# A change to a kernel

A Trainium2 kernel in raw Bass for eight cores. Each change is traced through the code before it is run; then its result is given, and at the end why.

## The inputs

From the reference program:

~~~python
kernel_name = 'mk_prb_d1_jaxref_1024_5dbbf7'
~~~

The reference program's inputs, by name, type and shape, before any split over the cores:

~~~text
L0_attn_x: float32 [32, 2048, 1024]
L0_attn_w_in: float32 [3072, 1024]
L0_attn_w_out: float32 [1024, 1024]
L0_ffn_weight_q: int8 [1024, 1024]
L0_ffn_weight_scale: float32 [1024]
L0_ffn_bias: float32 [1024]
~~~

## The kernel

This version passes the check below. Parts that the changes do not touch are left out, as marked.

~~~python
import numpy as np
import ml_dtypes
import concourse.bass as bass
import concourse.mybir as mybir
from concourse.bass_utils import run_bass_kernel_spmd
from contextlib import ExitStack
F32 = mybir.dt.float32
BF16 = mybir.dt.bfloat16
I8 = mybir.dt.int8
U32 = mybir.dt.uint32
ALU = mybir.AluOpType
AF = mybir.ActivationFunctionType
AX = mybir.AxisListType.X
BF = ml_dtypes.bfloat16
H = 16
E = 1024
TOK = 512
NCORES = 8
SEQ = 2048
SLOPES = [2.0 ** (-(h + 1) * 8.0 / H) for h in range(H)]
MAGIC = 12582912.0
SCALE = 0.125
NE = 7
CENTER = 32.0
NPB = 5
PAIR2 = 3
NXR = 3
ENGS = ("sync", "tensor", "vector", "scalar", "gpsimd")
SEM_OF = {"tensor": "T", "vector": "V", "scalar": "S", "gpsimd": "G"}
TILES = [4, 0, 1, 2, 3]
STEPS = 5
SLOTS = 8
PV_BEAT = {0: 4, 1: 4, 2: 5, 3: 5, 4: 6}
PV_BEAT_ODD = {0: 4, 1: 4, 2: 5, 3: 5, 4: 5}
PER_BLOCK = STEPS * SLOTS
PLAN = [
# ... lines 37 to 46 left out
    [("V", 0, 1), ("V", 0, 2), ("V", 0, 3), None, None],
    [None, ("K", 2, 0), ("Q", 2, 0), ("V", 1, 0), None],
    [None, ("K", 3, 0), ("Q", 3, 0), ("V", 1, 1), None],
    [("V", 1, 2), ("K", 4, 0), ("Q", 4, 0), ("V", 1, 3), None],
    [None, ("K", 5, 0), ("Q", 5, 0), None, None],
    [None, ("K", 6, 0), None, ("Q", 6, 0), None],
    [None, ("K", 7, 0), ("Q", 7, 0), None, None],
    PLAN[7],
]
XN_LOAD = {(0, 0): 0, (1, 0): 1, (2, 0): 2, (3, 0): 3}
XN_STAT = {(1, 1): 0, (2, 1): 1, (3, 1): 2, (4, 1): 3}
XN_NORM = {(1, 2): 0, (2, 2): 1, (3, 2): 2, (4, 2): 3}
XN_AMAX = {(1, 4): 0, (2, 4): 1, (3, 4): 2, (4, 4): 3}
XN_TURN_DMA = (5, 4)
XN_SCALES = (5, 0)
XR_LOAD_OWN = {(5, 0): 0, (7, 0): 1, (7, 3): 2}
XQ_MAKE_OWN = {(7, 1): 0}
XQ_TURN_OWN = {(7, 3): 0}
XR_LOAD = {(3, 3): 3}
XQ_MAKE = {(0, 2): 1, (1, 3): 2, (4, 2): 3}
XB_MAKE = {(0, 1): 0, (2, 3): 1, (4, 3): 2, (5, 2): 3}
XQ_TURN = {(0, 4): 1, (3, 2): 2, (4, 4): 3}
FROWS_AT = (2, 0)
LAST_SLOT = [("FO", 0, 0), ("FO", 0, 1), ("FO", 1, 0), ("FO", 1, 1), ("FO", 2, 0)]
END_PLAN = {(0, 0): ("F", 2, 1), (0, 2): ("F", 3, 0), (0, 3): ("F", 3, 1), (0, 4): ("P", 0, 0),
            (1, 0): ("P", 0, 1), (1, 1): ("P", 1, 0), (1, 2): ("P", 1, 1), (1, 3): ("P", 2, 0),
            (1, 4): ("P", 2, 1), (2, 0): ("P", 3, 0), (2, 1): ("P", 3, 1)}
LAST_LOAD = {(0, 1): 0, (0, 2): 1, (5, 0): 2, (6, 3): 3}
LAST_MAKE = {(4, 4): 0, (5, 3): 1, (6, 4): 2, (7, 2): 3}
LAST_TURN = {(5, 2): 0, (6, 3): 1, (7, 2): 2, (7, 4): 3}
LAST_BIAS = {(5, 2): 0, (6, 1): 1, (7, 1): 2}
END_BIAS = (0, 0)
FIRST_NORM = {(1, 0): 0, (1, 1): 1, (1, 2): 2, (1, 3): 3}
FIRST_TURN = {(1, 4): 0, (2, 0): 1, (2, 1): 2, (2, 2): 3}
FIRST_WEIGHTS = {(2, 4): (8, 9, 10, 11, 12, 13, 14, 15)}
FIRST_MEAN = {(2, 0): 0, (2, 1): 1, (2, 2): 2, (2, 3): 3}
FIRST_AMAX = {(0, 1): 0, (0, 2): 1, (0, 3): 2, (0, 4): 3}
FIRST_SCALES = (1, 0)
SECOND_LOAD = {(0, 3): 0, (0, 4): 1, (1, 0): 2, (1, 1): 3}
SECOND_STAT = {(1, 4): 0, (2, 1): 1, (2, 4): 2, (3, 2): 3}
SECOND_NORM = {(2, 0): 0, (2, 2): 1, (3, 0): 2, (3, 3): 3}
SECOND_AMAX = {(2, 2): 0, (2, 4): 1, (3, 2): 2, (3, 4): 3}
SECOND_TURN = (4, 1)
STORE_STEP = 2
def _split3(x):
    out = []
    rest = np.asarray(x, np.float64)
    for _ in range(3):
        part = rest.astype(np.float32).astype(BF)
        out.append(part)
        rest = rest - part.astype(np.float64)
    return out
def _host_constants():
    c = {}
    c["ident"] = np.eye(128, dtype=BF)
    jj = np.arange(128)[None, :]
    pp = np.arange(128)[:, None]
    tri = np.zeros((128, 256), BF)
    tri[:, 0:128] = np.where(jj > pp, 0.0, 1.0).astype(BF)
# ... lines 106 to 109 left out
    for h in range(2 * PAIR2):
        s8 = 8.0 * SLOPES[h]
        keys = _split3(-s8 * (pos + CENTER + 256.0))
        for slot in range(2):
            sign = 1.0 if slot == 0 else -1.0
            off = _split3(np.full(512, sign * s8 * 256.0))
            rows = [np.full(512, s8).astype(BF)] + keys + off
            for r in range(NE):
                er[h % 2, r, slot, h // 2] = rows[r]
    c["erows"] = er.reshape(2, NE, 2 * PAIR2 * 512)
    kb = np.zeros((128, H - 2 * PAIR2, 8), np.float32)
# ... lines 121 to 127 left out
    for v, (qrow, sign) in enumerate([(np.zeros(512, BF), 1.0), (q, -1.0), (q, 1.0)]):
        rows = [qrow] + [one] * 3 + [(one * BF(sign)).astype(BF)] * 3
        for r in range(NE):
            fr[v, r, :] = rows[r][None, :]
    c["frows"] = fr.reshape(3, NE, 1024)
    return c
class Prog:
    def __init__(self, sem_names):
        self.ops = {e: [] for e in ENGS}
        self.cnt = {s: 0 for s in sem_names}
    def op(self, eng, fn, waits=(), inc=True):
        sem = SEM_OF[eng] if inc else None
        self.ops[eng].append((fn, list(waits), sem, 1))
        if sem is None:
            return None
        self.cnt[sem] += 1
        return (sem, self.cnt[sem])
    def dma(self, eng, dst, src, sem, waits=()):
        self.ops[eng].append((lambda e, d=dst, s=src: e.dma_start(out=d, in_=s), list(waits), sem, 16))
        self.cnt[sem] += 16
        return (sem, self.cnt[sem])
    def turn(self, dst, src, sem, waits=()):
        self.ops["sync"].append((lambda e, d=dst, s=src: e.dma_start_transpose(d, s), list(waits), sem, 16))
        self.cnt[sem] += 16
        return (sem, self.cnt[sem])
    def emit(self, block, sems):
        for eng_name in ENGS:
            ops_list = self.ops[eng_name]
            deco = {"sync": block.sync, "tensor": block.tensor, "vector": block.vector,
                    "scalar": block.scalar, "gpsimd": block.gpsimd}[eng_name]
            def body(eng, ops_list=ops_list):
                seen = {}
                for fn, waits, sem, amt in ops_list:
                    for (s, v) in waits:
                        if v > seen.get(s, 0):
                            eng.wait_ge(sems[s], v)
                            seen[s] = v
                    inst = fn(eng)
                    if sem is not None:
                        inst.then_inc(sems[sem], amt)
            deco(body)
def build_nc(n_seq=4, n_blk=4):
    nc = bass.Bass("TRN2", target_bir_lowering=False)
    NT = n_seq * n_blk
    def dram(name, shape, dt, kind="ExternalInput"):
        return nc.dram_tensor(name, shape, dt, kind=kind).ap()
    xh = dram("x", [NT * TOK, E], F32)
    outh = dram("out", [NT * TOK, E], F32, "ExternalOutput")
    w2h = dram("w2", [16, 128, 1024], F32)
    wvh = dram("wv", [2, 128, 4096], F32)
# ... lines 178 to 187 left out
    with ExitStack() as ctx:
        def sb(name, shape, dt):
            return ctx.enter_context(nc.sbuf_tensor(name, shape, dt))
        wv_sb = sb("wv_sb", [128, 2 * 8 * 512], BF16)
        wout_sb = sb("wout_sb", [128, 8 * 1024], BF16)
        wq_sb = sb("wq_sb", [128, 8 * 1024], BF16)
# ... lines 194 to 197 left out
        tri_sb = sb("tri_sb", [128, 256], BF16)
        xpre = [sb(f"xpre{i}", [128, 1024], F32) for i in range(2)]
        xn = [sb(f"xn{i}", [128, 1024], BF16) for i in range(4)]
        xres = [sb(f"xres{i}", [128, 1024], F32) for i in range(3)]
        xqt = sb("xqt", [128, 512], F32)
        xq = sb("xq", [128, 1024], BF16)
        xqfm = [sb(f"xqfm{i}", [128, 1024], BF16) for i in range(2)]
        xnfm = [sb(f"xnfm{i}", [128, 8 * 512], BF16) for i in range(2)]
        qa = sb("qa", [128, 4 * 512], BF16)
        qb = sb("qb", [128, 4 * 512], BF16)
# ... lines 208 to 214 left out
        ofm = [sb(f"ofm{i}", [128, 8 * 512], BF16) for i in range(2)]
        rbuf = sb("r", [128, 512], F32)
        ubuf = [sb(f"u{i}", [128, 512], F32) for i in range(4)]
        small = sb("small", [128, 126], F32)
        small_at = 0
        def cut(n, w):
            nonlocal small_at
            o = small_at
            small_at += n * w
            return [small[:, o + i * w:o + (i + 1) * w] for i in range(n)]
        stbn = cut(4, 12)
        mv = cut(4, 2)
        veps = cut(4, 1)
        negm = cut(3, 4)
        rstd = cut(3, 4)
        amx = cut(2, 4)
        xs = cut(3, 4)
        rxs = cut(1, 4)[0]
        alpha = cut(3, 4)
        mhalf = cut(1, 1)[0]
        nmr = cut(1, 4)[0]
        def ps(name, cols):
            return ctx.enter_context(nc.psum_tensor(name, [128, cols], F32))
        sc = [ps(f"sc{i}", 1024) for i in range(2)]
        oa = ps("oa", 512)
        ob = ps("ob", 512)
        dn = [ps(f"dn{i}", 512) for i in range(2)]
        dma_sems = (["TN", "TQ0", "TQ1", "C", "CK", "CI", "CW", "CB", "XS2", "XS3", "WV0", "WV1", "WO", "WQ", "EA", "EB", "FA", "FB"]
                    + [f"W{i}" for i in range(4)] + [f"WB{i}" for i in range(16)] + [f"WG{i}" for i in range(4)] + [f"WS{i}" for i in range(4)]
                    + [f"XP{i}" for i in range(2)] + [f"XR{i}" for i in range(NXR)]
                    + [f"ST{i}" for i in range(8)])
        sem_names = ["T", "V", "S", "G"] + dma_sems
        sems = {s: ctx.enter_context(nc.semaphore(s)) for s in sem_names}
        P = Prog(sem_names)
        def kslot(h, slot, c0, w):
            t = ka if h % 2 == 0 else kb
            o = (slot * PAIR2 + h // 2) * 512 + c0
            return t[:, o:o + w]
        def k2slot(p, slot):
            o = (slot * (8 - PAIR2) + p - PAIR2) * 512
            return k2[:, o:o + 512]
        def q2tile(p):
            return q2[:, 512 * (p % 2):512 * (p % 2) + 512]
        def qtile(h, buf, c0, w):
            t = qa if h % 2 == 0 else qb
            return t[:, buf * 512 + c0:buf * 512 + c0 + w]
        def vlhs(h, slot, tc):
            o = ((slot * 4 + tc) * 8 + h // 2) * 192
            return vst[:, o:o + 128] if h % 2 == 0 else vst[:, o + 64:o + 192]
        def vdst(slot, tc, half):
            o = ((slot * 4 + tc) * 8 + half * 4) * 192
            v = vst[:, o:o + 768].rearrange("p (a h d) -> p a h d", a=4, h=3)
            return v[:, :, 0:3:2, :]
        def rows_of(t, tc):
            r = t * TOK + tc * 128
            return slice(r, r + 128)
        dn_free = [[], []]
        dn_next = 0
        sc_free = [[], []]
        o_free = []
        p_free = [[] for _ in range(NPB)]
        r_free = []
        u_free = [[] for _ in range(8)]
        wqk_free = [[] for _ in range(4)]
        wb_free = [[], []]
        wqk_ready = {}
        w2bf_done = {}
        k_done = {}
        q_done = {}
        v_done = {}
        k_seen = {}
        q_seen = {}
        v_seen = {}
        f_ready = {}
        ofm_done = {}
        ofm_free = [[], []]
        xnfm_ready = {}
        xnfm_free = [[], []]
        xpre_ready = {}
        xpre_free = [[], []]
        xn_ready = {}
        xn_free = [[] for _ in range(4)]
        xres_ready = {}
        xres_free = [[] for _ in range(NXR)]
        xb_ready = {}
        xq_ready = {}
        xq_free = []
        xqt_free = []
        xqfm_ready = {}
        xqfm_free = [[], []]
        stats = {}
        u_ready = {}
        sc_done = {}
# ... lines 308 to 312 left out
        after = []
        last_adds = []
        def xsrc(t, tc):
            if tc < 2 or t > 1:
                return xpre[tc % 2]
            return xres[tc - 2 + t]
        ci_tok = P.dma("sync", ident_sb[:, :], identh, "CI")
        for tc in range(4):
            xpre_ready[(0, tc)] = P.dma("sync", xsrc(0, tc)[:, :], xh[rows_of(0, tc), :],
                                        f"XP{tc}" if tc < 2 else f"XS{tc}")
        z = []
        for t_, r0, r1 in [(ka, 64, 128), (kb, 0, 64)]:
            z.append(P.op("scalar", lambda e, a=t_, r0=r0, r1=r1: e.memzero(a[r0:r1, :])))
        for t_, r0, r1 in [(qa, 64, 128), (qb, 0, 64)]:
            z.append(P.op("scalar", lambda e, a=t_, r0=r0, r1=r1: e.memzero(a[r0:r1, :])))
        e_tok = [P.dma("sync", ka[64:64 + NE, :], erowh[0], "EA", waits=[z[0]]),
                 P.dma("sync", kb[0:NE, :], erowh[1], "EB", waits=[z[1]])]
        def load_frows(buf, variant, waits):
            a = P.dma("sync", qa[64:64 + NE, buf * 512:buf * 512 + 1024], frowh[variant], "FA", waits=waits)
            b = P.dma("sync", qb[0:NE, buf * 512:buf * 512 + 1024], frowh[variant], "FB")
            return [a, b]
        f_odd = load_frows(2, 2, [z[2], z[3]])
        f_even = load_frows(0, 0, f_odd)
        for buf in range(2):
            f_ready[buf] = f_even
            f_ready[2 + buf] = f_odd
        c_tok = P.dma("sync", tri_sb[:, :], trih, "C")
        kb_tok = P.dma("sync", kbias_sb[:, :], kbiash, "CK")
        late_c = {}
        def load_late_constants():
            late_c["wsb"] = P.dma("sync", wsb_sb[:, :], wsbh, "CW")
            late_c["biasb"] = P.dma("sync", biasb_sb[:, :], biasbh, "CB")
        QK = [(k, p) for p in range(8) for k in ("K", "Q")]
        def fc_of(seq):
            kind, p = QK[seq % 16]
            return 8 + p if kind == "K" else p
        def wtile(seq):
            if seq < 16:
                t_ = wq_sb if seq < 8 else wout_sb
                return t_[:, 1024 * (seq % 8):1024 * (seq % 8) + 1024]
            return wqk[seq % 4][:, :]
        def load_first(seq, waits=()):
            wqk_ready[seq] = P.dma("gpsimd", wtile(seq), w2h[fc_of(seq)], f"WB{seq}", waits=waits)
        def load_wqk(seq):
            if not 16 <= seq < 16 * NT:
                return
            i = seq % 4
            if seq < 32:
                waits = wqk_free[i] + ([w2bf_done[seq - 4]] if seq >= 20 else [])
                wqk_ready[seq] = P.dma("gpsimd", wqk[i][:, :], w2h[fc_of(seq)], f"WG{i}", waits=waits)
            else:
                waits = list(wqk_free[i])
                if seq < 48:
                    waits += [w2bf_done[seq - 16], w2bf_done[28 + i]]
                wqk_ready[seq] = P.dma("sync", wqk[i][:, :], w2bf[fc_of(seq)], f"W{i}", waits=waits)
        def store_wqk(seq):
            if 16 <= seq < 32:
                w2bf_done[seq] = P.dma("sync", w2bf[fc_of(seq)], wqk[seq % 4][:, :], f"WS{seq % 4}",
                                       waits=[wqk_ready[seq]])
# ... lines 372 to 377 left out
        def load_wv0():
            wv_tok.append(P.dma("gpsimd", wv_sb[:, 0:4096], wvh[0], "WV0"))
        def set_ones():
            vones = vst[:, :].rearrange("p (a c) -> p a c", c=192)[:, :, 64:128]
            ones_tok.append(P.op("gpsimd", lambda e: e.memset(vones, 1.0)))
        def load_wv1():
            wv_tok.append(P.dma("gpsimd", wv_sb[:, 4096:8192], wvh[1], "WV1"))
        def load_wq():
            late_w["wq"] = P.dma("gpsimd", wq_sb[:, :], wqh, "WQ", waits=wb_free[0] + xnfm_ready[1])
        def load_wout():
            late_w["wout"] = P.dma("gpsimd", wout_sb[:, :], wouth, "WO", waits=wb_free[1] + xnfm_ready[1])
        def xn_load(t, tc):
            if (t, tc) not in xpre_ready:
                i = tc % 2
                if t == 1 and tc >= 2:
                    sem, free = f"XR{tc - 1}", xres_free[tc - 1]
                else:
                    sem, free = f"XP{i}", xpre_free[i]
                xpre_ready[(t, tc)] = P.dma("sync", xsrc(t, tc)[:, :], xh[rows_of(t, tc), :], sem, waits=free)
        def xn_stat(t, tc):
            i, g = tc % 4, t % 3
            x = xsrc(t, tc)
            P.op("vector", lambda e: e.bn_stats(out=stbn[i][:, 0:6], in_=x[:, 0:512]),
                 waits=[xpre_ready[(t, tc)]], inc=False)
            v = P.op("vector", lambda e: e.bn_stats(out=stbn[i][:, 6:12], in_=x[:, 512:1024]))
            v = P.op("vector", lambda e: e.bn_aggr(out=mv[i][:, :], in_=stbn[i][:, :]), waits=[v])
            n = P.op("gpsimd", lambda e: e.tensor_scalar(
                out=negm[g][:, tc:tc + 1], in0=mv[i][:, 0:1], scalar1=-1.0, scalar2=0.0,
                op0=ALU.mult, op1=ALU.add), waits=[v])
            d = P.op("gpsimd", lambda e: e.tensor_scalar(
                out=x[:, :], in0=x[:, :], scalar1=negm[g][:, tc:tc + 1], scalar2=1.0,
                op0=ALU.add, op1=ALU.mult), waits=[n])
            stats[("d", t, tc)] = d
            ve = P.op("gpsimd", lambda e: e.tensor_scalar(
                out=veps[i][:, :], in0=mv[i][:, 1:2], scalar1=1e-5, scalar2=1.0,
                op0=ALU.add, op1=ALU.mult))
            stats[("rstd", t, tc)] = P.op("gpsimd", lambda e: e.tensor_tensor(
                out=rstd[g][:, tc:tc + 1], in0=veps[i][:, :], in1=mhalf[:, :], op=ALU.pow),
                waits=[ve, g_half])
        def xn_first(tc):
            x = xsrc(0, tc)
            P.op("vector", lambda e: e.bn_stats(out=stbn[tc][:, 0:6], in_=x[:, 0:512]),
                 waits=[xpre_ready[(0, tc)]], inc=False)
            v = P.op("vector", lambda e: e.bn_stats(out=stbn[tc][:, 6:12], in_=x[:, 512:1024]))
            v = P.op("vector", lambda e: e.bn_aggr(out=mv[tc][:, :], in_=stbn[tc][:, :]), waits=[v])
            ve = P.op("gpsimd", lambda e: e.tensor_scalar(
                out=veps[tc][:, :], in0=mv[tc][:, 1:2], scalar1=1e-5, scalar2=1.0,
                op0=ALU.add, op1=ALU.mult), waits=[v])
            n = P.op("gpsimd", lambda e: e.tensor_scalar(
                out=negm[0][:, tc:tc + 1], in0=mv[tc][:, 0:1], scalar1=-1.0, scalar2=0.0,
                op0=ALU.mult, op1=ALU.add))
            r = P.op("gpsimd", lambda e: e.tensor_tensor(
                out=rstd[0][:, tc:tc + 1], in0=veps[tc][:, :], in1=mhalf[:, :], op=ALU.pow),
                waits=[ve, g_half])
            m = P.op("gpsimd", lambda e: e.tensor_tensor(
                out=nmr[:, tc:tc + 1], in0=negm[0][:, tc:tc + 1], in1=rstd[0][:, tc:tc + 1], op=ALU.mult),
                waits=[n, r])
            stats[("n", tc)] = n
            stats[("rstd", 0, tc)] = r
            xn_ready[(0, tc)] = P.op("scalar", lambda e: e.activation(
                out=xn[tc][:, :], in_=x[:, :], func=AF.Identity, bias=nmr[:, tc:tc + 1],
                scale=rstd[0][:, tc:tc + 1]), waits=[m])
        def xn_less_mean(tc):
            x = xsrc(0, tc)
            stats[("d", 0, tc)] = P.op("gpsimd", lambda e: e.tensor_scalar(
                out=x[:, :], in0=x[:, :], scalar1=negm[0][:, tc:tc + 1], scalar2=1.0,
                op0=ALU.add, op1=ALU.mult), waits=[stats[("n", tc)], xn_ready[(0, tc)]])
        def xn_norm(t, tc):
            i, g = tc % 4, t % 3
            x = xsrc(t, tc)
            tok = P.op("gpsimd", lambda e: e.tensor_scalar(
                out=xn[tc][:, :], in0=x[:, :], scalar1=rstd[g][:, tc:tc + 1], scalar2=1.0,
                op0=ALU.mult, op1=ALU.mult),
                waits=[stats[("rstd", t, tc)], stats[("d", t, tc)]] + xn_free[tc])
            xn_ready[(t, tc)] = tok
        def xn_amax(t, tc):
            i, g = tc % 4, t % 3
            x = xsrc(t, tc)
            tok = P.op("vector", lambda e: e.tensor_reduce(
                out=amx[t % 2][:, tc:tc + 1], in_=x[:, :], axis=AX, op=ALU.max,
                apply_absolute_value=True), waits=[stats[("d", t, tc)]])
            if t <= 1 and tc >= 2:
                xres_free[tc - 2 + t][:] = [tok, xn_ready[(t, tc)]]
            else:
                xpre_free[tc % 2][:] = [tok, xn_ready[(t, tc)]]
            stats[("amx", t, tc)] = tok
        def xn_scales(t):
            g = t % 3
            v = P.op("vector", lambda e: e.tensor_tensor(
                out=rxs[:, :], in0=amx[t % 2][:, :], in1=rstd[g][:, :], op=ALU.mult),
                waits=[stats[("rstd", t, 3)], stats[("amx", t, 3)]])
            v = P.op("vector", lambda e: e.tensor_scalar(
                out=xs[g][:, :], in0=rxs[:, :], scalar1=1e-6, scalar2=1.0 / 127.0,
                op0=ALU.max, op1=ALU.mult), waits=[v])
            v = P.op("vector", lambda e: e.reciprocal(out=rxs[:, :], in_=xs[g][:, :]), waits=[v])
            v = P.op("vector", lambda e: e.tensor_tensor(
                out=alpha[g][:, :], in0=rxs[:, :], in1=rstd[g][:, :], op=ALU.mult), waits=[v])
            stats[("alpha", t)] = v
        def turn(src, ready):
            nonlocal dn_next
            b = dn_next % 2
            dn_next += 1
            bank = dn[b][:, :].bitcast(BF16)
            tok = None
            for ec in range(8):
                tok = P.op("tensor", lambda e, ec=ec: e.transpose(
                    bank[:, 128 * ec:128 * (ec + 1)], src[:, 128 * ec:128 * (ec + 1)], ident_sb[:, :]),
                    waits=(ready + [ci_tok] + dn_free[b]) if ec == 0 else (), inc=(ec == 7))
            return b, bank, tok
        def xn_turn_dma(t):
            for tc in range(4):
                dst = xnfm[t % 2][:, :].rearrange("p (a b) -> p a b", b=512)[:, :, 128 * tc:128 * (tc + 1)]
                tok = P.turn(dst, xn[tc][:, :], "TN", [xn_ready[(t, tc)]] + xnfm_free[t % 2])
            for tc in range(4):
                xn_free[tc] = [tok]
            xnfm_ready[t] = [tok]
        def xn_turn(t, tc):
            b, bank, tok = turn(xn[tc], [xn_ready[(t, tc)]])
            xn_free[tc] = [tok]
            def evac():
                dst = xnfm[t % 2][:, :].rearrange("p (a b) -> p a b", b=512)[:, :, 128 * tc:128 * (tc + 1)]
                src = bank.rearrange("p (a b) -> p a b", a=8)
                if tc == 3:
                    s = P.op("scalar", lambda e: e.copy(out=dst, in_=src), waits=[tok])
                else:
                    s = P.op("vector", lambda e: e.tensor_copy(out=dst, in_=src), waits=[tok])
                dn_free[b] = [s]
                xnfm_ready.setdefault(t, []).append(s)
            after.append(evac)
        def xres_of(t, tc):
            if t == NT - 1 and tc < 2:
                return xpre[tc], xpre_free[tc], f"XP{tc}"
            i = (4 * t + (tc - 2 if t == NT - 1 else tc)) % NXR
            return xres[i], xres_free[i], f"XR{i}"
        def xr_load(t, tc):
            buf, free, sem = xres_of(t, tc)
            xres_ready[(t, tc)] = P.dma("sync", buf[:, :], xh[rows_of(t, tc), :], sem, waits=free)
        def xq_make(t, tc):
            buf, g = xres_of(t, tc)[0], t % 3
            for hf in range(2):
                cols = slice(512 * hf, 512 * hf + 512)
                a = P.op("gpsimd", lambda e, cols=cols: e.tensor_scalar(
                    out=xqt[:, :], in0=buf[:, cols], scalar1=negm[g][:, tc:tc + 1],
                    scalar2=alpha[g][:, tc:tc + 1], op0=ALU.add, op1=ALU.mult),
                    waits=[xres_ready[(t, tc)], stats[("alpha", t)]] + xqt_free)
                v = P.op("gpsimd", lambda e: e.tensor_scalar(
                    out=xqt[:, :], in0=xqt[:, :], scalar1=1.0, scalar2=MAGIC,
                    op0=ALU.mult, op1=ALU.add), waits=[a])
                v = P.op("gpsimd", lambda e, cols=cols: e.tensor_scalar(
                    out=xq[:, cols], in0=xqt[:, :], scalar1=1.0, scalar2=-MAGIC,
                    op0=ALU.mult, op1=ALU.add), waits=[v] + xq_free)
                xqt_free[:] = [v]
            xq_ready[(t, tc)] = v
            stats[("taken", t, tc)] = a
        def xq_bias(t, tc):
            buf = xres_of(t, tc)[0]
            for q in range(4):
                cols = slice(256 * q, 256 * q + 256)
                xb_ready[(t, tc)] = P.op("gpsimd", lambda e, cols=cols: e.tensor_tensor(
                    out=buf[:, cols], in0=buf[:, cols], in1=biasb_sb[:, cols], op=ALU.add),
                    waits=[late_c["biasb"], stats[("taken", t, tc)]])
        def xq_turn(t, tc):
            dst = xqfm[tc % 2][:, :].rearrange("p (a b) -> p a b", a=8)
            tok = P.turn(dst, xq[:, :], f"TQ{tc % 2}", [xq_ready[(t, tc)]] + xqfm_free[tc % 2])
            xq_free[:] = [tok]
            xqfm_ready[(t, tc)] = tok
        def group(n, lhs, rhs, waits):
            nonlocal dn_next
            b = dn_next % 2
            dn_next += 1
            tok = None
            for k in range(n):
                tok = P.op("tensor", lambda e, k=k: e.matmul(
                    out=dn[b][:, :], lhsT=lhs(k), rhs=rhs(k), start=(k == 0), stop=(k == n - 1)),
                    waits=(waits + dn_free[b]) if k == 0 else (), inc=(k == n - 1))
            return b, tok
        def group_kq(kind, t, p):
            seq = 16 * t + QK.index((kind, p))
            w = wtile(seq)
            b, tok = group(8, lambda k: w[:, 128 * k:128 * (k + 1)],
                           lambda k: xnfm[t % 2][:, 512 * k:512 * (k + 1)],
                           [wqk_ready[seq]] + xnfm_ready[t])
            if seq >= 16:
                wqk_free[seq % 4] = [tok]
            else:
                wb_free[seq // 8] = [tok]
            xnfm_free[t % 2] = [tok]
            if seq + 4 >= 32:
                load_wqk(seq + 4)
            def evac():
                if 20 <= seq + 4 < 32:
                    load_wqk(seq + 4)
                if p >= PAIR2:
                    if kind == "K":
                        dst, old = k2slot(p, t % 2), k_seen.get((t % 2, p), [])
                    else:
                        dst, old = q2tile(p), q_seen.get(("q2", p % 2), [])
                    v = P.op("vector", lambda e: e.tensor_copy(out=dst, in_=dn[b][:, :]), waits=[tok] + old)
                    dn_free[b] = [v]
                    (k_done if kind == "K" else q_done)[(t, p)] = [v]
                    return
                if kind == "K":
                    o = ((t % 2) * PAIR2 + p) * 512
                    da, db = ka[0:64, o:o + 512], kb[64:128, o:o + 512]
                    old = k_seen.get((t % 2, p), [])
                else:
                    buf = 2 * (t % 2) + p % 2
                    da, db = qa[0:64, buf * 512:buf * 512 + 512], qb[64:128, buf * 512:buf * 512 + 512]
                    old = q_seen.get(buf, [])
                s = P.op("scalar", lambda e: e.copy(out=da, in_=dn[b][0:64, :]), waits=[tok] + old)
                v = P.op("vector", lambda e: e.tensor_copy(out=db, in_=dn[b][64:128, :]), waits=[tok] + old)
                dn_free[b] = [s, v]
                (k_done if kind == "K" else q_done)[(t, p)] = [s, v]
            after.append(evac)
        def group_v(t, half, tc):
            b, tok = group(8, lambda k: xnfm[t % 2][:, 512 * k + 128 * tc:512 * k + 128 * (tc + 1)],
                           lambda k: wv_sb[:, 4096 * half + 512 * k:4096 * half + 512 * (k + 1)],
                           [wv_tok[half]] + xnfm_ready[t])
            xnfm_free[t % 2] = [tok]
            def evac():
                old = v_seen.get((t % 2, half), [])
                s2 = P.op("scalar", lambda e: e.copy(
                    out=vdst(t % 2, tc, half), in_=dn[b][:, :].rearrange("p (a h d) -> p a h d", a=4, h=2)),
                    waits=[tok] + old)
                dn_free[b] = [s2]
                v_done[(t, half)] = s2
            after.append(evac)
        def u_of(t, tc, half):
            i = 2 * tc + half
            if t == NT - 1 and tc >= 2:
                return i, xn[i - 4][:, :].bitcast(F32)
            return i % 4, ubuf[i % 4][:, :]
        def group_f(t, tc, half):
            b, tok = group(8, lambda k: xqfm[tc % 2][:, 128 * k:128 * (k + 1)],
                           lambda k: wq_sb[:, 1024 * k + 512 * half:1024 * k + 512 * (half + 1)],
                           [xqfm_ready[(t, tc)], late_w["wq"]])
            xqfm_free[tc % 2] = [tok]
            ui, u = u_of(t, tc, half)
            g = t % 3
            cols = slice(512 * half, 512 * half + 512)
            def evac():
                v = P.op("vector", lambda e: e.scalar_tensor_tensor(
                    out=u[:, :], in0=dn[b][:, :], scalar=xs[g][:, tc:tc + 1],
                    in1=wsb_sb[:, cols], op0=ALU.mult, op1=ALU.mult),
                    waits=(xn_free[ui - 4] if ui >= 4 else []) + [tok, late_c["wsb"]] + u_free[ui])
                dn_free[b] = [v]
                u_ready[(t, tc, half)] = v
                if t == NT - 1:
                    last_adds.append((t, tc, half))
            after.append(evac)
        def add_rows(t, tc, half, ready):
            _, u = u_of(t, tc, half)
            buf, free, _ = xres_of(t, tc)
            for q in range(2):
                a = P.op("gpsimd", lambda e, q=q: e.tensor_tensor(
                    out=u[:, 256 * q:256 * q + 256], in0=u[:, 256 * q:256 * q + 256],
                    in1=buf[:, 512 * half + 256 * q:512 * half + 256 * q + 256], op=ALU.add),
                    waits=[ready, xb_ready[(t, tc)]])
            free[:] = [a]
            return a
        def group_p(t, tc, half):
            of = ofm[t % 2]
            b, tok = group(8, lambda k: of[:, 512 * k + 128 * tc:512 * k + 128 * (tc + 1)],
                           lambda k: wout_sb[:, 1024 * k + 512 * half:1024 * k + 512 * (half + 1)],
                           [ofm_done[(t, 7)], late_w["wout"]])
            ofm_free[t % 2] = [tok]
            ui, u = u_of(t, tc, half)
            cols = slice(512 * half, 512 * half + 512)
            def evac():
                v = P.op("vector", lambda e: e.tensor_tensor(
                    out=u[:, :], in0=dn[b][:, :], in1=u[:, :], op=ALU.add),
                    waits=[tok, u_ready[(t, tc, half)]])
                dn_free[b] = [v]
                a = v if t == NT - 1 else add_rows(t, tc, half, v)
                st = P.dma("sync", outh[rows_of(t, tc), 512 * half:512 * half + 512], u[:, :],
                           f"ST{ui}", waits=[a])
                u_free[ui] = [st]
            after.append(evac)
        def dense(t, item):
# ... lines 657 to 659 left out
            if kind in ("K", "Q", "V"):
                if 0 <= t < NT:
                    group_v(t, a, c) if kind == "V" else group_kq(kind, t, a)
            elif kind in ("K+", "Q+", "V+"):
                if t + 1 < NT:
                    group_v(t + 1, a, c) if kind == "V+" else group_kq(kind[0], t + 1, a)
            elif kind == "FO":
# ... lines 667 to 669 left out
        def parts(t, j):
            first = t % n_blk == 0
            if j == 4:
                return [(4, 0, 512)]
            if j == 3:
                return [] if first else [(3, 0, 512)]
            cut = 128 * (j + 1)
            return ([] if first else [(j, 0, cut)]) + [(j + 5, cut, 512)]
        def key_of(t, c):
            return (t % 2, c - 4) if c >= 4 else ((t - 1) % 2, c)
        def scores(b, t, p, j):
            todo = parts(t, j)
            if not todo:
                return
            buf = 2 * (t % 2) + p % 2
            waits = (sc_free[b % 2] + k_done[(t, p)] + q_done[(t, p)] + f_ready[buf] + e_tok)
            tok = None
            for hp in range(2):
                h = 2 * p + hp
                for (c, c0, c1) in todo:
                    slot, tc = key_of(t, c)
                    last = hp == 1 and c == todo[-1][0]
                    tok = P.op("tensor", lambda e, h=h, slot=slot, tc=tc, c0=c0, c1=c1, hp=hp: e.matmul(
                        out=sc[b % 2][:, 512 * hp + c0:512 * hp + c1],
                        lhsT=kslot(h, slot, 128 * tc, 128), rhs=qtile(h, buf, c0, c1 - c0),
                        start=True, stop=True), waits=waits, inc=last)
                    waits = ()
            sc_done[b] = tok
            q_seen[buf] = [tok]
            for slot in range(2):
                k_seen[(slot, p)] = [tok]
        def scores2(b, t, p, j):
# ... lines 702 to 708 left out
            for (c, c0, c1) in todo:
                slot, tc = key_of(t, c)
                for hp in range(2):
                    r = slice(64 * hp, 64 * hp + 64)
                    tok = P.op("tensor", lambda e, r=r, slot=slot, tc=tc, c0=c0, c1=c1, hp=hp: e.matmul(
                        out=sc[b % 2][:, 512 * hp + c0:512 * hp + c1],
# ... lines 715 to 737 left out
        def exps(b, t, j):
            todo = parts(t, j)
            if not todo:
                return
            c0 = todo[0][1]
            pt = pbuf[b % NPB][:, :].rearrange("p (h c) -> p h c", h=2)[:, :, c0:512]
            st = sc[b % 2][:, :].rearrange("p (h c) -> p h c", h=2)[:, :, c0:512]
            exp_done[b] = P.op("scalar", lambda e: e.activation(out=pt, in_=st, func=AF.Exp, scale=SCALE),
                               waits=[sc_done[b]] + p_free[b % NPB])
            sc_free[b % 2] = [exp_done[b]]
# ... lines 748 to 787 left out
        def den(t, p, tok):
            r = rbuf
            P.op("scalar", lambda e: e.activation(out=r[0:64, :], in_=oa[64:128, :], func=AF.Ln),
                 waits=[tok] + r_free, inc=False)
            s = P.op("scalar", lambda e: e.activation(out=r[64:128, :], in_=ob[0:64, :], func=AF.Ln))
            return P.op("scalar", lambda e: e.activation(out=r[:, :], in_=r[:, :], func=AF.Exp, scale=-1.0),
                        waits=[s])
        def norm(t, p, tok):
            r = rbuf
            dst = ofm[t % 2]
            old = ofm_free[t % 2] if p == 0 else []
            P.op("vector", lambda e: e.tensor_tensor(
                out=dst[0:64, 512 * p:512 * (p + 1)], in0=oa[0:64, :], in1=r[0:64, :], op=ALU.mult),
                waits=[tok] + old, inc=False)
            v = P.op("vector", lambda e: e.tensor_tensor(
                out=dst[64:128, 512 * p:512 * (p + 1)], in0=ob[64:128, :], in1=r[64:128, :], op=ALU.mult))
            o_free[:] = [v]
            r_free[:] = [v]
            ofm_done[(t, p)] = v
        last_mask = None
        for t in range(-1, NT + 1):
            for slot in range(SLOTS):
                for i in range(STEPS):
                    b = PER_BLOCK * (t + 1) + STEPS * slot + i
                    at = (slot, i)
                    own = 0 <= t < NT
                    j = TILES[i]
                    halves = own and slot >= PAIR2
# ... lines 816 to 834 left out
                    if own:
# ... lines 836 to 841 left out
                        if j in n_tiles:
                            beat = b - i + (PV_BEAT_ODD if halves and slot % 2 else PV_BEAT)[i]
                            pv_plan.setdefault(beat, []).append((b, t, slot, j, j == n_tiles[-1]))
                    if t == NT:
                        if at in END_PLAN:
                            dense(t, END_PLAN[at])
                    else:
                        dense(t, LAST_SLOT[i] if t == NT - 1 and slot == 7 else (PLAN_0 if t == 0 else PLAN)[slot][i])
                    if 0 < t + 1 < NT and at == (SECOND_TURN if t == 0 else XN_TURN_DMA):
                        xn_turn_dma(t + 1)
                    if t + 1 == 0 and at in FIRST_TURN:
                        xn_turn(0, FIRST_TURN[at])
                    load_at, make_at, turn_at = (
                        (LAST_LOAD, LAST_MAKE, LAST_TURN) if t == NT - 1
                        else (XR_LOAD_OWN, XQ_MAKE_OWN, XQ_TURN_OWN))
                    if own and at in turn_at:
                        xq_turn(t, turn_at[at])
                    if 0 <= t - 1 < NT - 1 and at in XQ_TURN:
                        xq_turn(t - 1, XQ_TURN[at])
                    for (bp, tp, pp, jp, lastp) in pv_plan.pop(b, []):
# ... lines 862 to 865 left out
                    if t + 1 == 0:
# ... lines 867 to 880 left out
                        if at in FIRST_MEAN:
                            xn_less_mean(FIRST_MEAN[at])
                    elif t + 1 < NT:
                        load, stat, norm_at, amax, scales_at = (
                            (SECOND_LOAD, SECOND_STAT, SECOND_NORM, SECOND_AMAX, XN_SCALES) if t == 0
# ... lines 886 to 889 left out
                            xn_scales(0)
                        if at in load:
                            xn_load(t + 1, load[at])
                        if at in stat:
                            xn_stat(t + 1, stat[at])
                        if at in norm_at:
                            xn_norm(t + 1, norm_at[at])
                        if at in amax:
                            xn_amax(t + 1, amax[at])
                        if at == scales_at:
                            xn_scales(t + 1)
                    if own and at in load_at:
                        xr_load(t, load_at[at])
                    if own and at in make_at:
                        xq_make(t, make_at[at])
                    if 0 <= t - 1 < NT - 1:
                        if at in XR_LOAD:
                            xr_load(t - 1, XR_LOAD[at])
                        if at in XQ_MAKE:
                            xq_make(t - 1, XQ_MAKE[at])
                        if at in XB_MAKE:
                            xq_bias(t - 1, XB_MAKE[at])
                    for item in [k for k in last_adds if (k[0], k[1]) in xb_ready]:
                        last_adds.remove(item)
                        u_ready[item] = add_rows(*item, u_ready[item])
                    if t == NT - 1 and at in LAST_BIAS:
                        xq_bias(t, LAST_BIAS[at])
                    if t == NT and at == END_BIAS:
                        xq_bias(t - 1, 3)
                    if t == 0 and at == (1, 0):
                        for seq in range(16, 20):
                            load_wqk(seq)
                    if t == 0 and at == (6, 0):
                        for seq in range(16, 20):
                            store_wqk(seq)
                    if t == 1 and slot < 6 and i == STORE_STEP:
                        for seq in range(20 + 2 * slot, 22 + 2 * slot):
                            store_wqk(seq)
                    if t == 0 and at == (2, 0):
                        load_late_constants()
                    if t == 0 and at == (5, 1):
                        load_wq()
                    if t == 0 and at == (7, 0):
                        load_wout()
                    if own and at == FROWS_AT and t % 2 == 1 and t + 1 < NT:
                        fr = load_frows(0, 0 if (t + 1) % n_blk == 0 else 1, q_seen[0] + q_seen[1])
                        f_ready[0] = f_ready[1] = fr
        for f in after:
            f()
        P.ops["sync"].append((lambda e: e.nop(), [(s, P.cnt[s]) for s in dma_sems if P.cnt[s]], None, 1))
        block = ctx.enter_context(nc.Block())
        P.emit(block, sems)
    return nc
def _shard_inputs(L0_attn_x, L0_attn_w_in, L0_attn_w_out, L0_ffn_weight_q,
                  L0_ffn_weight_scale, L0_ffn_bias, n_seq=4, n_cores=NCORES):
    x = np.ascontiguousarray(np.asarray(L0_attn_x, np.float32))
# ... lines 946 to 967 left out
def kernel(L0_attn_x, L0_attn_w_in, L0_attn_w_out, L0_ffn_weight_q,
           L0_ffn_weight_scale, L0_ffn_bias):
    in_maps = _shard_inputs(L0_attn_x, L0_attn_w_in, L0_attn_w_out,
                            L0_ffn_weight_q, L0_ffn_weight_scale, L0_ffn_bias)
    nc = build_nc(n_seq=4, n_blk=4)
    res = run_bass_kernel_spmd(nc, in_maps, core_ids=list(range(NCORES)))
    out = np.concatenate([r["out"].reshape(4, SEQ, E) for r in res.results], axis=0)
    return np.ascontiguousarray(out.astype(np.float32))
~~~

## The check

Each version is built for the chip and then run in the instruction-level simulator with its race detector on. The run must end, and the outputs must be finite and agree with the reference within bounds. A version can fail by a data race, a semaphore race, a deadlock, NaN or inf, wrong values, a read of memory that it has not written, or a refusal by the build. The simulator fills memory that was never written with NaN and refuses most reads of bytes that still belong to an earlier tile. The race detector takes semaphore waits and drains, with what follows from them, as order. Queue order serves between TensorE's matmuls and transposes, except in the row-tile case below; on another engine it does not order a compute instruction's write after an earlier compute instruction's read, whatever the distance. It also counts as data races, when nothing orders them, two engines on one PSUM bank and 32-partition quadrant, reads included; two matmuls from different row tiles of one tiling mode into one bank and quadrant; and two Pool instructions in which different Q7 cores both read or both write the same 16 partitions, the cores being counted from each operand's start partition. A wait on an engine's compute instruction covers its earlier compute instructions. Most reads of SBUF or PSUM bytes last written under another tensor's name are refused, padding included.

## Change 1, to the kernel above

~~~diff
--- before.py
+++ after.py
@@ -71,11 +71,10 @@
 END_PLAN = {(0, 0): ("F", 2, 1), (0, 2): ("F", 3, 0), (0, 3): ("F", 3, 1), (0, 4): ("P", 0, 0),
             (1, 0): ("P", 0, 1), (1, 1): ("P", 1, 0), (1, 2): ("P", 1, 1), (1, 3): ("P", 2, 0),
             (1, 4): ("P", 2, 1), (2, 0): ("P", 3, 0), (2, 1): ("P", 3, 1)}
-LAST_LOAD = {(0, 1): 0, (0, 2): 1, (5, 0): 2, (6, 3): 3}
-LAST_MAKE = {(4, 4): 0, (5, 3): 1, (6, 4): 2, (7, 2): 3}
-LAST_TURN = {(5, 2): 0, (6, 3): 1, (7, 2): 2, (7, 4): 3}
-LAST_BIAS = {(5, 2): 0, (6, 1): 1, (7, 1): 2}
-END_BIAS = (0, 0)
+LAST_LOAD = {(0, 1): 0, (0, 2): 1, (1, 3): 2, (1, 4): 3}
+LAST_MAKE = {(3, 4): 0, (4, 4): 1, (5, 4): 2, (6, 3): 3}
+LAST_TURN = {(4, 2): 0, (5, 2): 1, (6, 2): 2, (7, 1): 3}
+LAST_BIAS = {(4, 3): 0, (5, 2): 1, (6, 1): 2, (7, 1): 3}
 FIRST_NORM = {(1, 0): 0, (1, 1): 1, (1, 2): 2, (1, 3): 3}
 FIRST_TURN = {(1, 4): 0, (2, 0): 1, (2, 1): 2, (2, 2): 3}
 FIRST_WEIGHTS = {(2, 4): (8, 9, 10, 11, 12, 13, 14, 15)}
@@ -277,6 +276,7 @@
         u_free = [[] for _ in range(8)]
         wqk_free = [[] for _ in range(4)]
         wb_free = [[], []]
+        wv_free = [[], []]
         wqk_ready = {}
         w2bf_done = {}
         k_done = {}
@@ -505,14 +505,38 @@
                 xnfm_ready.setdefault(t, []).append(s)
             after.append(evac)
         def xres_of(t, tc):
-            if t == NT - 1 and tc < 2:
-                return xpre[tc], xpre_free[tc], f"XP{tc}"
-            i = (4 * t + (tc - 2 if t == NT - 1 else tc)) % NXR
+            if t == NT - 1:
+                if tc < 2:
+                    return xpre[tc], xpre_free[tc], f"XP{tc}"
+                return wv_sb[:, 2048 * (tc - 2):2048 * (tc - 1)].bitcast(F32), wv_free[0], f"XS{tc}"
+            i = (4 * t + tc) % NXR
             return xres[i], xres_free[i], f"XR{i}"
         def xr_load(t, tc):
             buf, free, sem = xres_of(t, tc)
             xres_ready[(t, tc)] = P.dma("sync", buf[:, :], xh[rows_of(t, tc), :], sem, waits=free)
+        def xqfm_of(t, tc):
+            if t == NT - 1:
+                return wv_sb[:, 4096 + 1024 * tc:5120 + 1024 * tc], wv_free[1]
+            return xqfm[tc % 2][:, :], xqfm_free[tc % 2]
+        def xq_make_last(tc):
+            t = NT - 1
+            buf, g = xres_of(t, tc)[0], t % 3
+            for hf in range(2):
+                cols = slice(512 * hf, 512 * hf + 512)
+                tmp = xn[hf][:, :].bitcast(F32)
+                a = P.op("vector", lambda e, cols=cols, tmp=tmp: e.tensor_scalar(
+                    out=tmp, in0=buf[:, cols], scalar1=negm[g][:, tc:tc + 1],
+                    scalar2=alpha[g][:, tc:tc + 1], op0=ALU.add, op1=ALU.mult),
+                    waits=[xres_ready[(t, tc)], stats[("alpha", t)]] + xn_free[hf] + xnfm_free[NT % 2])
+                v = P.op("vector", lambda e, hf=hf, tmp=tmp: e.tensor_scalar(
+                    out=xnfm[NT % 2][:, 1024 * tc + 512 * hf:1024 * tc + 512 * hf + 512], in0=tmp,
+                    scalar1=MAGIC, scalar2=MAGIC, op0=ALU.add, op1=ALU.subtract), waits=[a])
+            xq_ready[(t, tc)] = v
+            stats[("taken", t, tc)] = a
         def xq_make(t, tc):
+            if t == NT - 1:
+                xq_make_last(tc)
+                return
             buf, g = xres_of(t, tc)[0], t % 3
             for hf in range(2):
                 cols = slice(512 * hf, 512 * hf + 512)
@@ -537,9 +561,12 @@
                     out=buf[:, cols], in0=buf[:, cols], in1=biasb_sb[:, cols], op=ALU.add),
                     waits=[late_c["biasb"], stats[("taken", t, tc)]])
         def xq_turn(t, tc):
-            dst = xqfm[tc % 2][:, :].rearrange("p (a b) -> p a b", a=8)
-            tok = P.turn(dst, xq[:, :], f"TQ{tc % 2}", [xq_ready[(t, tc)]] + xqfm_free[tc % 2])
-            xq_free[:] = [tok]
+            dst, free = xqfm_of(t, tc)
+            dst = dst.rearrange("p (a b) -> p a b", a=8)
+            src = xnfm[NT % 2][:, 1024 * tc:1024 * tc + 1024] if t == NT - 1 else xq[:, :]
+            tok = P.turn(dst, src, f"TQ{tc % 2}", [xq_ready[(t, tc)]] + free)
+            if t < NT - 1:
+                xq_free[:] = [tok]
             xqfm_ready[(t, tc)] = tok
         def group(n, lhs, rhs, waits):
             nonlocal dn_next
@@ -594,6 +621,7 @@
                            lambda k: wv_sb[:, 4096 * half + 512 * k:4096 * half + 512 * (k + 1)],
                            [wv_tok[half]] + xnfm_ready[t])
             xnfm_free[t % 2] = [tok]
+            wv_free[half][:] = [tok]
             def evac():
                 old = v_seen.get((t % 2, half), [])
                 s2 = P.op("scalar", lambda e: e.copy(
@@ -608,10 +636,11 @@
                 return i, xn[i - 4][:, :].bitcast(F32)
             return i % 4, ubuf[i % 4][:, :]
         def group_f(t, tc, half):
-            b, tok = group(8, lambda k: xqfm[tc % 2][:, 128 * k:128 * (k + 1)],
+            rows, free = xqfm_of(t, tc)
+            b, tok = group(8, lambda k: rows[:, 128 * k:128 * (k + 1)],
                            lambda k: wq_sb[:, 1024 * k + 512 * half:1024 * k + 512 * (half + 1)],
                            [xqfm_ready[(t, tc)], late_w["wq"]])
-            xqfm_free[tc % 2] = [tok]
+            free[:] = [tok]
             ui, u = u_of(t, tc, half)
             g = t % 3
             cols = slice(512 * half, 512 * half + 512)
@@ -914,8 +943,6 @@
                         u_ready[item] = add_rows(*item, u_ready[item])
                     if t == NT - 1 and at in LAST_BIAS:
                         xq_bias(t, LAST_BIAS[at])
-                    if t == NT and at == END_BIAS:
-                        xq_bias(t - 1, 3)
                     if t == 0 and at == (1, 0):
                         for seq in range(16, 20):
                             load_wqk(seq)
~~~

### Trace

1. The diff, hunk by hunk.
 - Tables: last-block loads, makes, turns and biases move earlier, and `END_BIAS` goes.
 - `wv_free` is added.
 - `xres_of`: for t=15, tc 2 and 3 move to `wv_sb` columns 0:2048 and 2048:4096 as F32, semaphores XS2 and XS3.
 - `xqfm_of`: for t=15 the transposed rows go to `wv_sb` columns 4096+1024·tc.
 - `xq_make_last`: vector ops, scratch `xn[0]`/`xn[1]`, output in `xnfm[0]`.
 - `xq_turn`: new destination and source, still semaphore `TQ{tc % 2}`.
 - `group_v` records `wv_free[half]`.
 - `group_f` reads through `xqfm_of` and updates its list.
 - The end bias call goes.

2. Shapes, with NT=16 and NT%2=0. `wv_sb` is 8192 bf16 wide. 2048 bf16 bitcast to F32 gives 1024 columns, the width of an x row. The tc=3 destination is 7168:8192, in bounds. `xnfm[0]` is 4096 wide and tc=3 ends at 4096. `xn[hf]` bitcast is 512 F32, matching `cols`. All operands are SBUF, legal for Vector, Pool and DMA, and each bitcast keeps its tensor's name. Only a few list entries are added, so space does not change.

3. Do the loads overwrite V weights still in use? Loads of tc 2 and 3 are at (1,3) and (1,4), waiting `wv_free[0]`. The PV plan uses `PV_BEAT` 5 for i=2 and i=3, so pair 0 needs all four half-0 V tiles by about (1,0), and their groups must already be issued. The T wait then covers the reads. XS2 and XS3 were used once each, at t=0, and those loads were waited on long before. This closes, given that PLAN itself is left out.

4. Half 1: the first turn is at (4,2), waiting `wv_free[1]`. Half 1 feeds pairs 4 to 7, needed from about (4,4) to (5,0). Whether the last V group for half 1 precedes (4,2) depends on PLAN, which is left out (PLAN_0 has it at (3,3)). No fault is shown.

5. Is `xnfm[0]` free? Its last readers are the t=14 groups, and `xn_turn_dma` is not called for t+1=16. The first vector op waits `xnfm_free[NT % 2]`, a T token, and `v` follows behind `waits=[a]`. `xn[0]`/`xn[1]` were last read by the t=15 transposes; `xn_free[hf]` is the TN total of all four, reached only when all have landed. `negm` is Pool data, and `alpha` was computed after a wait on `rstd` of tile 3, which covers it. These close.

6. Does the scratch reuse race? The op `a` for tc=1 at (4,4) writes `xn[0]`, which `v` for tc=0 read at (3,4). No listed wait names that `v`, and queue order on Vector does not serve here. An indirect path exists wherever the dense groups fill the steps: a vector evacuation after (3,4) goes into `dn_free`, the group two later waits for it on PE, and the next evacuation waits that group's T token. Two `dn` banks make this close in about three steps, and the makes are at least four apart. PLAN is left out, so this is likely ordered but not shown.

7. The same scratch becomes `u` for tc=2. The write to `xn[0]` after `FO 2 0` at (7,4) waits that group, which waits the evacuation of the group at (7,2), issued after the tc=3 make at (6,3). A wait on a later V value covers the earlier read. This closes.

8. Bias: `xq_bias` waits `stats[("taken", t, tc)]`, the second `a`. The makes at (3,4), (4,4), (5,4), (6,3) precede the biases at (4,3), (5,2), (6,1), (7,1). The buffer is not read by later vector steps of the make. This closes.

9. The turn semaphores. TQ0 takes tc 0 and 2 of every t. Blocks 0 to 14 give 30 turns, so 480. Then (15,0) has target 496 and (15,2) has target 512. TQ1 likewise gives 496 for (15,1) and 512 for (15,3). Who observes 496 on TQ0 before the next turn adds to it?

10. Before the change, the turn waited `xqfm_free[tc % 2]`, the token of the last `group_f` on that buffer. That group had itself waited for the previous turn on the same TQ, so at most one turn per semaphore was in flight. The buffer wait was also the semaphore's guard.

11. After it, the wait is `[xq_ready[(t, tc)]] + free` with `free = wv_free[1]`. For (15,2) at (6,2), `xq_ready` is the vector `v` issued at (5,4), and `wv_free[1]` is still the last `group_v` token, because no `group_f` for t=15 has been issued: `LAST_SLOT` starts with ("FO", 0, 0) at (7,0). The only waits on `xqfm_ready[(15, 0)]` are in `group_f`. So when (15,2) may issue, no engine has waited for TQ0 ≥ 496, and nothing makes it follow the completion of (15,0) from (4,2).

12. Could the sync queue order the two by itself? Both are HWDGE transposes from sync. The Trainium skill states, on its DMA page, that completion is not FIFO per issuing engine, and that two DMAs in flight on one semaphore let one's engine increments fill the other's count. Other sync waits between them name T, V, G or other DMA counts. Vector's make of tc=2 reads the loaded `wv_sb` rows and `xn`, with no TQ wait. No transitive path observes the end of (15,0), since its first reader is later in PE order.

13. The consequence: PE at (7,0) waits TQ0 ≥ 496 for `group_f(15,0,0)`, while (15,2) may already be adding to TQ0. Increments of either turn can meet that wait. In a timed run the data would probably have landed, so values alone might look right; the detector takes waits as order, and this wait does not identify its producer.

14. Other places of the same kind. (14,3) turns on TQ1 at (4,4) and (15,1) at (5,2); `wv_free[1]` and `xq_ready` do not observe (14,3) unless its F group came early and some sync wait covers it. (14,2) at (3,2) and (15,0) at (4,2) are a similar pair, depending on PLAN. (15,3) at (7,1) waits FO 0 1, which observes TQ0 only, while FO 1 0 at (7,2) waits TQ1 ≥ 496. That pair is certain too.

15. Deadlock: (15,3) on sync waits a T token of FO 0 1, which needs turn (15,0), earlier on sync, and `wq`. No cycle appears.

16. Weighing: the scratch reuse of step 6 is possible but probably ordered. The TQ0 pair (15,0)/(15,2) and the TQ1 pair (15,1)/(15,3) lost their guard on every schedule, because the buffers became distinct while the semaphores stayed shared. The forecast is a semaphore race on TQ0 or TQ1.

Verdict before the run: it fails with a semaphore race (chance of passing: 7 in 100).

### Result

The version failed with a semaphore race.

~~~text
SemaphoreRace: PE (I-11631) waits for semaphore $105 TQ0 >= 480, which can be met by SP (I-1176) (incremented it to 480) and also by SP (I-1185) (incremented it to 496): on hardware the wait may pass after either.
~~~

## Trying a fix

Step 14's pair, by step 9's arithmetic: TQ0 480 is turn (14,2), awaited by PE's `group_f`, and 496 is (15,0), no longer held back by `xqfm_free[0]`. All four last-block turns share the slip, so each needs its own semaphore.

~~~diff
--- before.py
+++ after.py
@@ -242,5 +242,5 @@
                     + [f"W{i}" for i in range(4)] + [f"WB{i}" for i in range(16)] + [f"WG{i}" for i in range(4)] + [f"WS{i}" for i in range(4)]
                     + [f"XP{i}" for i in range(2)] + [f"XR{i}" for i in range(NXR)]
-                    + [f"ST{i}" for i in range(8)])
+                    + [f"ST{i}" for i in range(8)] + [f"TL{i}" for i in range(4)])
         sem_names = ["T", "V", "S", "G"] + dma_sems
         sems = {s: ctx.enter_context(nc.semaphore(s)) for s in sem_names}
@@ -565,5 +565,6 @@
             dst = dst.rearrange("p (a b) -> p a b", a=8)
             src = xnfm[NT % 2][:, 1024 * tc:1024 * tc + 1024] if t == NT - 1 else xq[:, :]
-            tok = P.turn(dst, src, f"TQ{tc % 2}", [xq_ready[(t, tc)]] + free)
+            sem = f"TL{tc}" if t == NT - 1 else f"TQ{tc % 2}"
+            tok = P.turn(dst, src, sem, [xq_ready[(t, tc)]] + free)
             if t < NT - 1:
                 xq_free[:] = [tok]
~~~

TQ0 and TQ1 end at block 14, whose turns keep their buffer guard, and each TL semaphore takes one turn. The semaphores grow from 63 to 67. The scratch reuse looks closed: each make's second `v` waits for a later Vector count than the first `v`. The left-out PLAN could still place a half-1 V group after the first turn into `wv_sb`, which is the main remaining risk. Chance of passing: 86 in 100.

The patched version passed the check.

The pass confirms that separate semaphores for the last block's turns cure the race; it also shows the `wv_sb` reuse and the `xn` scratch ordered for the checker, though the patched version was not run on a chip. No overlap or part of the change is given up. `group_f` still runs `free[:] = [tok]` for block 15, so turn (15,3) keeps a wait for `FO 0 1` that its own rows do not need. That wait also makes the try's "each needs its own semaphore" stricter than the rule: `FO 0 1` comes after PE's wait for turn (15,0), so (15,0) and (15,3) could have shared one.

## Why change 1 failed

The rule is in the message and on the Trainium skill's DMA page: completion is not FIFO per issuing engine, and two DMAs on one semaphore can fill each other's count. Before the change, the buffer's free token was the last F group's, which came after that group's own wait on the turn. A chip could let PE read an unfinished `xqfm[0]`. The hazard is real; how often it strikes was not run.

The trace in hindsight. The forecast was right. Steps 9 to 11 decided it: the count after 30 turns, and a buffer wait that had also guarded the semaphore.

Step 6 is wrong that the scratch order is not shown and hangs on the dense groups. Within each make, the second `v` waits for the second `a`, and a wait on an engine's compute instruction covers its earlier compute instructions, so the first `v` has read `xn[0]` before the next make writes it. In the next make the first `v` waits for its `a`, which covers the earlier read of `xn[1]` in the same way.

Steps 11 and 13 followed (15,0)/(15,2), a valid pair on the printed lines. The message names the earlier pair, which step 14 listed and left "depending on PLAN"; that doubt is settled. TQ1 was not reported; the patched version moves its last turns to `TL1` and `TL3`.

Steps 3, 4 and 14 rested partly on left-out PLAN rows. The patched version keeps the `wv_sb` reuse and the `xn` scratch of step 6, so both are ordered for the checker.

To carry over. When DMA destinations that shared a buffer are given separate ones, check whether the old buffer-free wait also kept one transfer at a time on their semaphore. If so, a transfer that is now ordered neither after the wait for an earlier one's count nor after that earlier one's completion needs another semaphore or a new wait, unless every wait takes the total of them all.
